# A change to a kernel

A Trainium2 kernel in raw Bass. Each change is traced through the code before it is run; then its result is given, and at the end why.

## The kernel

This version passes the check below. Parts that the changes do not touch are left out, as marked.

~~~python
from contextlib import ExitStack
import numpy as np
import concourse.bass as bass
from concourse import mybir
F32 = mybir.dt.float32
BF16 = mybir.dt.bfloat16
F16 = mybir.dt.float16
I32 = mybir.dt.int32
U32 = mybir.dt.uint32
ALU = mybir.AluOpType
ACT = mybir.ActivationFunctionType
AX = mybir.AxisListType
P = 128
B, S, D = 64, 32, 256
SK = 257
T = B * S
# ... lines 17 to 33 left out
class Count:
    def __init__(self, sem, credit=0, unit=1):
        self.sem, self.credit, self.unit, self.base = sem, credit, unit, 0
    def at(self, n):
        return (n + self.credit + self.base) * self.unit
    def next(self):
        self.base += 1
# ... lines 41 to 49 left out
    def count(self, name, credit=0, unit=1):
        self.counts.append(Count(self.ctx.enter_context(self.nc.semaphore(name)), credit, unit))
        return self.counts[-1]
def group(g):
    return bass.ds(g * TG, TG)
# ... lines 55 to 57 left out
CONST = {"ident": P, "pair": 2 * S, "repeat": 2 * S, "causal": P, "iota": P, "earlier": 16, "before": P, "token": NT, "spare": SLOT_TILES, "sequence": P // S}
def const_table():
# ... lines 60 to 62 left out
    parts = {
# ... lines 64 to 70 left out
        "token": 1 + p + P * np.arange(NT)[None, :],
# ... lines 72 to 74 left out
    return np.concatenate([np.asarray(parts[n], np.float32) for n in CONST], axis=1)
# ... lines 76 to 102 left out
class Boundary:
    def __init__(self, weights, produce=None, project=None, take=None, fetch=None, prepare=None, rows=False, units=0):
        self.plain, self.split = weights
        self.produce, self.project, self.take = produce, project, take
        self.fetch, self.prepare, self.rows, self.units = fetch, prepare, rows, units
def boundary(k, b):
# ... lines 109 to 113 left out
    with ExitStack() as ctx, nc.Block() as block:
# ... lines 115 to 131 left out
        def _(sp):
# ... lines 133 to 138 left out
            if b.rows:
                for t in range(NT):
                    sp.wait_ge(k.l_low.sem, k.l_low.at(t + 1))
                    sp.dma_start(k.n_rows[t * P:(t + 1) * P, :], row[t % 4][:, :, :].rearrange("p x d -> p (x d)")).then_inc(k.l_rows[t % 4].sem, 16)
# ... lines 143 to 179 left out
        def _(act):
# ... lines 181 to 187 left out
            def high(t):
                act.wait_ge(k.l_normed.sem, k.l_normed.at(t + 1))
                act.wait_ge(k.l_turn.sem, k.l_turn.at(t - 3))
                if b.rows and t >= 4:
# ... lines 192 to 272 left out
    for s, n in ((k.l_added, H if b.produce else 0), (k.l_made, H if b.produce else 0), (k.l_stats, NT), (k.l_varied, H), (k.l_std, H), (k.l_inv, H), (k.l_normed, NT), (k.l_high, NT),
                 (k.l_low, NT), (k.l_turn, NT), (k.l_turned, NT), (k.split_loaded, len(b.split)), (k.split_high, len(pieces)), (k.split_done, len(pieces)), (k.plain_loaded, len(b.plain))):
        s.base += n
    if b.rows:
        for q in range(4):
            k.l_rows[q].base += NT // 4
    k.projected.base += G * b.units
    k.p_taken.base += G * b.units
# ... lines 281 to 306 left out
def heads_attention(k, stage):
# ... lines 308 to 329 left out
    with ExitStack() as ctx:
# ... lines 331 to 350 left out
        with nc.Block() as block:
            @block.sync
            def _(sp):
                def fetch(i, p):
                    b = 2 * i + p
                    sp.wait_ge(k.a_centred.sem, k.a_centred.at(b - 1))
                    sp.dma_start(ctx_t[p][:, :, :], k.dram["ctx_t"][bass.ds(b, 1), :, :].rearrange("o (c p) n -> p (o c) n", p=P)).then_inc(k.a_ctx[p].sem, 16)
                    sp.wait_ge(k.a_maskb.sem, k.a_maskb.at(b - 1))
                    for r in range(4):
                        sp.dma_start(mask_i[p][r * S:(r + 1) * S, :], k.dram["mask"][bass.ds(b, 1), :, :].rearrange("o s n -> (o s) n")).then_inc(k.a_mask[p].sem, 16)
# ... lines 361 to 364 left out
            def _(pe):
# ... lines 366 to 387 left out
                def scores(i, p):
# ... lines 389 to 391 left out
                    for c in range(C):
                        for r in range(4):
                            rows = slice(r * S, (r + 1) * S)
                            pe.matmul(ps[c * 64:(c + 1) * 64, SB + r, 0:SK], k.repeat_bf[rows, :], mask_b[p][rows, :], start=True, stop=False)
                    pe.wait_ge(k.a_kcopied.sem, k.a_kcopied.at(b + 1))
                    pe.wait_ge(k.a_qblk.sem, k.a_qblk.at(b + 1))
                    for c in range(C):
                        for r in range(4):
                            rows = slice(r * S, (r + 1) * S)
                            last = pe.matmul(ps[c * 64:(c + 1) * 64, SB + r, 0:SK], q_blk[p][rows, c, :], k_t[p][rows, c, :], start=False, stop=True)
# ... lines 402 to 502 left out
            def _(pool):
                def queries_and_mask(i, p):
# ... lines 505 to 507 left out
                    q = q_t[:, :, bass.ds(b * S, S)].unsqueeze(2).broadcast_to([P, C, 2, S])
# ... lines 509 to 526 left out
            def _(dve):
# ... lines 528 to 557 left out
                def own(i, p):
# ... lines 559 to 561 left out
                    dve.scalar_tensor_tensor(o_half[:, :, :], both[:, :, 0, :], pair[:, 0:1], v_last[:, :, bass.ds(b, 1)].broadcast_to([P, C, S]), ALU.mult, ALU.add).then_inc(k.a_osum.sem, 1)
                    dve.wait_ge(k.a_osum.sem, k.a_osum.at(b + 1))
                    dve.scalar_tensor_tensor(o_t[:, :, bass.ds(b * S, S)], both[:, :, 1, :], pair[:, S:S + 1], o_half[:, :, :], ALU.mult, ALU.add).then_inc(k.a_own.sem, 1)
# ... lines 565 to 708 left out
class Mixture:
    def __init__(self, n, experts, chosen, blocks, width, shared_weight):
        self.n, self.E, self.K, self.blocks, self.width, self.shared_weight = n, experts, chosen, blocks, width, shared_weight
        self.tiles = T * chosen // P + experts - 1
# ... lines 713 to 717 left out
class Routing:
    def __init__(self, k, mix, ctx):
        self.w = k.sb("r_w", [P, mix.K, NT], ctx=ctx)
        self.choice = k.sb("r_choice", [P, NT, 8], ctx=ctx)
        self.token = k.sb("r_token", [P, mix.tiles], I32, ctx=ctx)
        self.dest = k.sb("r_dest", [P, mix.tiles], I32, ctx=ctx)
        self.expert = k.sb("r_expert", [P, mix.tiles], I32, ctx=ctx)
def route(k, mix, wg, wh, wl, scores, choose, r):
    nc, ps, c_ = k.nc, k.ps, k.c
    E, K, NTL = mix.E, mix.K, mix.tiles
    LB, PB, SB = 7, 6, 5
    with ExitStack() as ctx, nc.Block() as block:
# ... lines 730 to 790 left out
        def _(dve):
# ... lines 792 to 852 left out
            for kk in range(K):
                for t in range(NT):
                    u = kk * NT + t
                    dve.wait_ge(k.m_placed.sem, k.m_placed.at(u - 3))
                    dve.tensor_scalar(hot_lo[u % 4][:, :], iota_h[:, :], lo_f[:, kk, t:t + 1], c_["token"][:, t:t + 1], ALU.is_equal, ALU.mult)
# ... lines 858 to 865 left out
            dve.tensor_scalar(r.token[:, :], row_f[:, 0, :], 1.0, 0.0, ALU.subtract, ALU.max).then_inc(k.m_chain.sem, 1)
# ... lines 867 to 870 left out
    for s, n in ((k.m_logits, 1), (k.m_counted, 1),
                 (k.m_prefixed, 1), (k.m_onehot, NT * K), (k.m_placed, NT * K), (k.m_shift, 1), (k.m_expd, 1), (k.t_cast, mix.blocks),
                 (k.t_wlow, mix.blocks), (k.t_raw[0], (mix.blocks + 1) // 2), (k.t_raw[1], mix.blocks // 2)):
        s.base += n
# ... lines 875 to 877 left out
class Experts:
    def __init__(self, k, eng, mix, r, tiles):
        self.k, self.eng, self.mix, self.r, self.tiles = k, eng, mix, r, tiles
        self.known = {}
    def of(self, s):
        if self.r is None:
            return self.mix.E
        if s not in self.known:
            n = min(AT_ONCE, self.tiles - s)
# ... lines 887 to 891 left out
def first_tiles(k, mix, wh, wl, b1, r=None):
    nc, ps = k.nc, k.ps
    shared = r is None
    N = NT if shared else mix.tiles
# ... lines 896 to 898 left out
    with ExitStack() as ctx, nc.Block() as block:
# ... lines 900 to 904 left out
        else:
            y = [k.sb(f"{name}_y{p}", [P, D], ctx=ctx) for p in range(2)]
            rows = [k.sb(f"rows{b}", [P, 2 * D], F16, ctx=ctx) for b in range(4)]
# ... lines 908 to 913 left out
        def _(pe):
            experts = Experts(k, pe, mix, r, N)
            def turn(s):
                pe.wait_ge(k.t_rows[s % 4].sem, k.t_rows[s % 4].at(s // 4 + 1))
                pe.wait_ge(k.t_xcopied.sem, k.t_xcopied.at(s - 1))
                out = ps[:, XB + s % 2, 0:D].bitcast(F16)
                for x in range(2 * C):
                    last = pe.transpose(out[:, x * P:(x + 1) * P], rows[s % 4][:, x * P:(x + 1) * P], k.ident_h[:, :])
                last.then_inc(k.t_trans.sem, 1)
# ... lines 923 to 964 left out
        def _(act):
            experts = Experts(k, act, mix, r, N)
            def silu(s):
                e = experts.of(s)
                for f in range(FC):
# ... lines 970 to 973 left out
                    last = act.activation(h32[n][:, at:at + P], ps[:, UB + 2 * (s % 2) + n, at:at + P], ACT.Silu, scale=1 / (WS * NS), bias=b1[:, bass.ds(e * FC + f, 1)])
# ... lines 975 to 988 left out
                else:
                    act.wait_ge(k.t_down.sem, k.t_down.at(s + 1))
                    if s >= 2:
                        act.wait_ge(k.t_stored[s % 2].sem, k.t_stored[s % 2].at(s // 2))
                    act.activation(y[s % 2][:, :], ps[:, YB + s % 2, 0:D], ACT.Copy, scale=1 / (WS * HS)).then_inc(k.t_ycopied.sem, 1)
        @block.vector
        def _(dve):
            def take(s):
                dve.wait_ge(k.t_trans.sem, k.t_trans.at(s + 1))
                dve.wait_ge(k.t_up.sem, k.t_up.at(2 * (s - 1)))
                dve.tensor_copy(x_s[s % 2][:, :, :, :].rearrange("p x c n -> p (x c n)"), ps[:, XB + s % 2, 0:D].bitcast(F16)).then_inc(k.t_xcopied.sem, 1)
            def split(s):
                dve.wait_ge(k.t_down.sem, k.t_down.at(s - 1))
                for n in range(2):
                    piece = slice(n * HALF, (n + 1) * HALF)
                    h, high, low = h32[n][:, :], hs[s % 2][0][:, piece], hs[s % 2][1][:, piece]
                    dve.wait_ge(k.t_act.sem, k.t_act.at(2 * s + n + 1))
                    dve.tensor_scalar(high, h, HS, None, ALU.mult).then_inc(k.t_high.sem, 1)
                    dve.wait_ge(k.t_high.sem, k.t_high.at(2 * s + n + 1))
                    dve.scalar_tensor_tensor(low, h, HS, high, ALU.mult, ALU.subtract).then_inc(k.t_low.sem, 1)
            def add(s):
                dve.wait_ge(k.t_down.sem, k.t_down.at(s + 1))
                dve.scalar_tensor_tensor(k.x[:, s, :], ps[:, YB + s % 2, 0:D], mix.shared_weight / (WS * HS), k.x[:, s, :], ALU.mult, ALU.add).then_inc(k.t_ycopied.sem, 1)
            def cast_low(q):
                dve.wait_ge(k.t_cast.sem, k.t_cast.at(q + 1))
                dve.scalar_tensor_tensor(wl[:, q, :], raw[q % 2][:, :], WS, wh[:, q, :], ALU.mult, ALU.subtract).then_inc(k.t_wlow.sem, 1)
            if not shared:
                take(0)
                take(1)
                take(2)
            split(0)
            split(1)
            for s in range(N):
                if not shared and s + 3 < N:
                    take(s + 3)
                if s + 2 < N:
                    split(s + 2)
                if shared:
                    add(s)
                    for q in range(s * F, (s + 1) * F):
                        cast_low(q)
        @block.sync
        def _(sp):
            if shared:
                for q in range(N * F):
                    sp.wait_ge(k.t_wlow.sem, k.t_wlow.at(q - 1))
                    sp.dma_start(raw[q % 2][:, :], k.dram[f"m{mix.n}_w"][q, :, :]).then_inc(k.t_raw[q % 2].sem, 16)
        @block.gpsimd
        def _(pool):
            def gather(s):
                pool.wait_ge(k.t_trans.sem, k.t_trans.at(s - 3))
                pool.indirect_dma_start(rows[s % 4][:, :], None, k.n_rows, bass.IndirectOffsetOnAxis(ap=r.token[:, s:s + 1], axis=0)).then_inc(k.t_rows[s % 4].sem, 16)
            def scatter(s):
                pool.wait_ge(k.t_ycopied.sem, k.t_ycopied.at(s + 1))
                pool.indirect_dma_start(k.y_rows, bass.IndirectOffsetOnAxis(ap=r.dest[:, s:s + 1], axis=0), y[s % 2][:, :], None).then_inc(k.t_stored[s % 2].sem, 16)
            if not shared:
                for s in range(4):
                    gather(s)
                for s in range(N):
                    if s + 4 < N:
                        gather(s + 4)
                    scatter(s)
                for p in range(2):
                    pool.wait_ge(k.t_stored[p].sem, k.t_stored[p].at((N + 1 - p) // 2))
    for s in (k.t_down, k.t_ycopied):
        s.base += N
    for s in (k.t_up, k.t_act, k.t_high, k.t_low):
        s.base += 2 * N
    if shared:
        for s in (k.t_cast, k.t_wlow):
            s.base += N * F
        for p in range(2):
            k.t_raw[p].base += N * F // 2
    else:
        for s in (k.t_trans, k.t_xcopied):
            s.base += N
        for p in range(2):
            k.t_stored[p].base += (N + 1 - p) // 2
        for b in range(4):
            k.t_rows[b].base += (N + 3 - b) // 4
# ... lines 1069 to 1075 stand in the diff
    with ExitStack() as ctx, nc.Block() as block:
        h32 = [k.sb(f"h{b}", [P, 2, P], ctx=ctx) for b in range(4)]
        hs = [k.sb(f"hs{b}", [P, 3, P], F16, ctx=ctx) for b in range(4)]
        raw = [k.sb(f"raw{b}", [P, mix.width], ctx=ctx) for b in range(4)]
# ... lines 1080 to 1085 stand in the diff
            return tuple(x_s[u % 4][:, x, :, :] for x in range(2))
        def casts(u):
            return range(2 * u, 2 * u + 2) if u < 2 else range(u + 2, u + 3) if u + 2 < mix.E else ()
        @block.tensor
        def _(pe):
            shared, routed = Experts(k, pe, mix, None, NT), Experts(k, pe, mix, r, mix.tiles)
            def expert(u):
# ... lines 1093 to 1099 stand in the diff
                    last = pe.transpose(out[:, x * P:(x + 1) * P], rows[s % R][:, x * P:(x + 1) * P], k.ident_h[:, :])
                last.then_inc(k.t_trans.sem, 1)
            def ascend(u, j):
                e, x = expert(u), source(u)
                if j == 0:
                    if u >= NT:
                        pe.wait_ge(k.t_xcopied.sem, k.t_xcopied.at(u - NT + 1))
                    if u == NT:
                        pe.wait_ge(k.t_wlow.sem, k.t_wlow.at(mix.E))
                    pe.wait_ge(k.t_low.sem, k.t_low.at(u - 3))
                products = [(w, a, c) for w, a in three((wh, wl), x) for c in range(C)]
                for n, (w, a, c) in enumerate(products):
                    last = pe.matmul(ps[:, UB + u % 4, j * P:(j + 1) * P], at_block(w, e, c * UP + j * P, P), a[:, c, :], start=(n == 0), stop=(n == len(products) - 1))
                if j == 2:
                    last.then_inc(k.t_up.sem, 1)
            def descend(u, j):
                e, out, h = expert(u), ps[:, YB + u % 2, 0:D], hs[u % 4]
                if j == 0:
                    pe.wait_ge(k.t_low.sem, k.t_low.at(u + 1))
                    if u < NT + 2:
                        pe.wait_ge(k.t_added.sem, k.t_added.at(u - 1))
                    else:
                        pe.wait_ge(k.t_ycopied.sem, k.t_ycopied.at(u - NT - 1))
                    pe.matmul(out, h[:, 0, :], at_block(wh, e, DOWN, D), start=True, stop=False)
                    pe.matmul(out, h[:, 1, :], at_block(wh, e, DOWN, D), start=False, stop=False)
                elif j == 1:
                    pe.matmul(out, h[:, 2, :], at_block(wh, e, DOWN + D, D), start=False, stop=False)
                    pe.matmul(out, h[:, 0, :], at_block(wl, e, DOWN, D), start=False, stop=False)
                else:
                    pe.matmul(out, h[0:REST, 2, :], at_block(wl[0:REST, :, :], e, DOWN + D, D), start=False, stop=True).then_inc(k.t_down.sem, 1)
                    routed.done(u - NT)
            for u in range(2):
                for j in range(3):
                    ascend(u, j)
            for u in range(N):
                if NT <= u + 3 < N:
                    turn(u + 3)
                for j in range(3):
                    if u + 2 < N:
                        ascend(u + 2, j)
                    descend(u, j)
        @block.scalar
        def _(act):
            def take(u):
                s = u - NT
                act.wait_ge(k.t_trans.sem, k.t_trans.at(s + 1))
                act.wait_ge(k.t_up.sem, k.t_up.at(u - 3))
                act.activation(x_s[u % 4][:, :, :, :].rearrange("p x c n -> p (x c n)"), ps[:, XB + s % 2, 0:D].bitcast(F16), ACT.Copy).then_inc(k.t_xcopied.sem, 1)
            def silu(u):
                act.wait_ge(k.t_up.sem, k.t_up.at(u + 1))
                act.wait_ge(k.t_low.sem, k.t_low.at(u - 3))
                act.activation(h32[u % 4][:, :, :].rearrange("p j n -> p (j n)"), ps[:, UB + u % 4, 0:2 * P], ACT.Silu, scale=1 / (WS * NS)).then_inc(k.t_act.sem, 1)
            def cast(e):
                act.wait_ge(k.t_raw[e % 4].sem, k.t_raw[e % 4].at(e // 4 + 1))
                act.activation(wh[:, e, :], raw[e % 4][:, :], ACT.Copy, scale=WS).then_inc(k.t_cast.sem, 1)
            def result(u):
                s = u - NT
                act.wait_ge(k.t_down.sem, k.t_down.at(u + 1))
                if s >= 4:
                    act.wait_ge(k.t_stored[s % 4].sem, k.t_stored[s % 4].at(s // 4))
                act.activation(y[s % 4][:, :], ps[:, YB + u % 2, 0:D], ACT.Copy, scale=1 / (WS * HS)).then_inc(k.t_ycopied.sem, 1)
            silu(0)
            silu(1)
            for u in range(N):
                if NT <= u + 3 < N:
                    take(u + 3)
                if u + 2 < N:
                    silu(u + 2)
                for e in casts(u):
                    cast(e)
                if u >= NT:
                    result(u)
        @block.vector
        def _(dve):
            def gate(u):
                h, z = h32[u % 4], hs[u % 4]
                dve.wait_ge(k.t_down.sem, k.t_down.at(u - 3))
                dve.wait_ge(k.t_act.sem, k.t_act.at(u + 1))
                dve.scalar_tensor_tensor(h[:, 0, :], ps[:, UB + u % 4, 2 * P:3 * P], HS / (WS * NS), h[:, 0, :], ALU.mult, ALU.mult)
                dve.scalar_tensor_tensor(h[0:REST, 1, :], ps[REST:P, UB + u % 4, P:2 * P], HS / (WS * NS), h[0:REST, 1, :], ALU.mult, ALU.mult).then_inc(k.t_gated.sem, 1)
                dve.wait_ge(k.t_gated.sem, k.t_gated.at(u + 1))
                dve.tensor_copy(z[:, 0, :], h[:, 0, :])
                dve.tensor_copy(z[0:REST, 2, :], h[0:REST, 1, :]).then_inc(k.t_high.sem, 1)
                dve.wait_ge(k.t_high.sem, k.t_high.at(u + 1))
                dve.tensor_tensor(z[:, 1, :], h[:, 0, :], z[:, 0, :], ALU.subtract)
                dve.tensor_tensor(z[REST:P, 2, :], h[0:REST, 1, :], z[0:REST, 2, :], ALU.subtract).then_inc(k.t_low.sem, 1)
            def add(u):
                dve.wait_ge(k.t_down.sem, k.t_down.at(u + 1))
                dve.scalar_tensor_tensor(k.x[:, u, :], ps[:, YB + u % 2, 0:D], mix.shared_weight / (WS * HS), k.x[:, u, :], ALU.mult, ALU.add).then_inc(k.t_added.sem, 1)
            def cast_low(e):
                dve.wait_ge(k.t_cast.sem, k.t_cast.at(e + 1))
                dve.scalar_tensor_tensor(wl[:, e, :], raw[e % 4][:, :], WS, wh[:, e, :], ALU.mult, ALU.subtract).then_inc(k.t_wlow.sem, 1)
            gate(0)
            gate(1)
            for u in range(N):
                if u + 2 < N:
                    gate(u + 2)
                if u < NT:
                    add(u)
                for e in casts(u):
                    cast_low(e)
        @block.sync
        def _(sp):
            for e in range(mix.E):
                sp.wait_ge(k.t_wlow.sem, k.t_wlow.at(e - 3))
                sp.dma_start(raw[e % 4][:, :], k.dram[f"m{mix.n}_w"][e, :, :]).then_inc(k.t_raw[e % 4].sem, 16)
        @block.gpsimd
# ... lines 1207 to 1221 stand in the diff
    for s in (k.t_up, k.t_act, k.t_gated, k.t_high, k.t_low, k.t_down):
        s.base += N
    k.t_added.base += NT
    for s in (k.t_cast, k.t_wlow):
        s.base += mix.E
    for s in (k.t_trans, k.t_xcopied, k.t_ycopied):
        s.base += mix.tiles
# ... lines 1229 to 1236 stand in the diff
    CB = 4
    with ExitStack() as ctx, nc.Block() as block:
        y = [k.sb(f"c_y{p}", [P, K, D], ctx=ctx) for p in range(4)]
        if biases is not None:
            cw_t = k.sb("cw_t", [E + 1, T], ctx=ctx)
            hot = k.sb("cw_hot", [P, K, NT, E], ctx=ctx)
            cw = k.sb("cw", [P, NT, E + 1], ctx=ctx)
        @block.sync
        def _(sp):
            chosen = k.y_rows[0:K * T, :].rearrange("(k t p) d -> t p k d", k=K, p=P)
            def store(t):
                sp.wait_ge(k.g_added.sem, k.g_added.at(t + 1))
                sp.dma_start(out[t * P:(t + 1) * P, :], k.x[:, t, :]).then_inc(k.out_stored.sem, 16)
            for t in range(NT):
                sp.wait_ge(k.g_added.sem, k.g_added.at(t - 3))
                sp.dma_start(y[t % 4][:, :, :], chosen[t]).then_inc(k.g_load[t % 4].sem, 16)
                if out is not None and t >= 4:
                    store(t - 4)
            if fetch is not None:
                fetch(sp)
            if out is not None:
                for t in range(NT - 4, NT):
                    store(t)
                sp.wait_ge(k.out_stored.sem, k.out_stored.at(NT))
        if biases is not None:
            @block.tensor
            def _(pe):
                pe.wait_ge(k.m_cw.sem, k.m_cw.at(1))
                for t in range(NT):
                    last = pe.transpose(ps[0:E + 1, t // 4, (t % 4) * P:(t % 4 + 1) * P], cw[:, t, :], c_["ident"])
                last.then_inc(k.m_cwt.sem, 1)
                pe.wait_ge(k.g_weights.sem, k.g_weights.at(1))
                for s in range(NT // 2):
                    pe.wait_ge(k.g_based.sem, k.g_based.at(s - 3))
                    for t in (2 * s, 2 * s + 1):
                        last = pe.matmul(ps[:, CB + s % 4, t % 2 * D:(t % 2 + 1) * D], cw_t[:, t * P:(t + 1) * P], biases[:, :], start=True, stop=True)
                    last.then_inc(k.g_biased.sem, 1)
        @block.vector
        def _(dve):
            if biases is not None:
                dve.memset(cw[:, :, E:E + 1], mix.shared_weight)
                for n in range(K):
                    last = dve.tensor_tensor(hot[:, n, :, :], c_["iota"][:, 0:E].unsqueeze(1).broadcast_to([P, NT, E]), r.choice[:, :, n:n + 1].broadcast_to([P, NT, E]), ALU.is_equal)
                last.then_inc(k.m_chain.sem, 1)
                dve.wait_ge(k.m_chain.sem, k.m_chain.next())
                for n in range(K):
                    last = dve.tensor_tensor(hot[:, n, :, :], hot[:, n, :, :], r.w[:, n, :].unsqueeze(2).broadcast_to([P, NT, E]), ALU.mult)
                last.then_inc(k.m_chain.sem, 1)
                dve.wait_ge(k.m_chain.sem, k.m_chain.next())
                dve.tensor_tensor(cw[:, :, 0:E], hot[:, 0, :, :], hot[:, 1, :, :], ALU.add).then_inc(k.m_cw.sem, 1)
                dve.wait_ge(k.m_cwt.sem, k.m_cwt.at(1))
                dve.tensor_copy(cw_t[:, :].rearrange("e (g n) -> e g n", g=G), ps[0:E + 1, 0:G, :]).then_inc(k.g_weights.sem, 1)
            for t in range(0, NT, 2):
                pair = (t, t + 1)
                if biases is not None:
                    both = k.x[:, t:t + 2, :].rearrange("p t d -> p (t d)")
                    dve.wait_ge(k.g_biased.sem, k.g_biased.at(t // 2 + 1))
                    dve.tensor_tensor(both, both, ps[:, CB + t // 2 % 4, :], ALU.add).then_inc(k.g_based.sem, 1)
                    dve.wait_ge(k.g_based.sem, k.g_based.at(t // 2 + 1))
                for n in range(K):
                    for q in pair:
                        if n == 0:
                            dve.wait_ge(k.g_load[q % 4].sem, k.g_load[q % 4].at(q // 4 + 1))
                        else:
                            dve.wait_ge(k.g_part.sem, k.g_part.at((K - 1) * t + 2 * n - 1 + (q - t)))
                        last = dve.scalar_tensor_tensor(k.x[:, q, :], y[q % 4][:, n, :], r.w[:, n, q:q + 1], k.x[:, q, :], ALU.mult, ALU.add)
                        last.then_inc((k.g_part if n < K - 1 else k.g_added).sem, 1)
    k.g_added.base += NT
    k.g_part.base += (K - 1) * NT
    if biases is not None:
        for s, n in ((k.m_cw, 1), (k.m_cwt, 1), (k.g_weights, 1), (k.g_biased, NT // 2), (k.g_based, NT // 2)):
            s.base += n
    for p in range(4):
        k.g_load[p].base += NT // 4
def at_block(w, q, lo, n):
    size = 2 * w.shape[2]
    octets = w[:, :, :].rearrange("p q n -> p (q n)").bitcast(mybir.dt.uint8)
    return octets[:, bass.ds(q * size + 2 * lo, 2 * n)].bitcast(F16)
def stage_first_mixture_and_attentions(k):
    nc, ps = k.nc, k.ps
    mix = MIX0
    with ExitStack() as stage:
# ... lines 1319 to 1322 left out
        boundary(k, Boundary(weights, rows=True))
# ... lines 1324 to 1363 left out
class Ring:
    SLOTS = 5
    def __init__(self, k, ctx):
        self.k = k
        self.turned = k.sb("b_ctx_t", [P, self.SLOTS, QB, C, SK], ctx=ctx)
        self.rows = k.sb("b_ctx", [P, self.SLOTS, QB, 2, D], ctx=ctx)
# ... lines 1370 to 1373 left out
    def fetch_rows(self, eng, n):
        k, a = self.k, n % self.SLOTS
        rows = k.dram["ctx"][n * QB:(n + 1) * QB, :, :]
        for r in range(2):
            eng.dma_start(self.rows[:, a, :, r, :], rows[:, r * P:(r + 1) * P, :].rearrange("j p d -> p j d")).then_inc(k.b_ctx[a].sem, 16)
        eng.dma_start(self.last[:, a, :], rows[:, 2 * P:SK, :].rearrange("j o d -> j (o d)")).then_inc(k.b_ctx[a].sem, 16)
QB = 4
# ... lines 1381 to 1398 left out
def single_attention(k, stage, qp_t, ring, combine_with):
# ... lines 1400 to 1439 left out
    with ExitStack() as ctx:
# ... lines 1441 to 1452 left out
        with nc.Block() as block:
# ... lines 1454 to 1465 left out
            def _(pe):
# ... lines 1467 to 1483 left out
                def weigh(n):
# ... lines 1485 to 1489 left out
                    for r in range(2):
                        for j in range(QB):
                            last = pe.matmul(ps[j * S:(j + 1) * S, OB + p, 0:D], p_t[p][:, r, j * S:(j + 1) * S], ring.rows[:, a, j, r, :],
# ... lines 1493 to 1681 left out
def stage_second_mixture(k):
    nc, ps = k.nc, k.ps
    mix = MIX1
    with ExitStack() as stage:
        r = Routing(k, mix, stage)
        weights = stage_weights(k, stage, ["L1_ffn_gate_bias"], ["L1_ffn_gate_w_t"])
        boundary(k, Boundary(weights, rows=True))
# ... lines 1689 to 1692 left out
        combine(k, mix, r, out=k.dram["out"])
# ... lines 1694 to 1763 left out
def build(nc, dram):
    with ExitStack() as ctx:
# ... lines 1766 to 1769 left out
        k.n_h, k.n_l = k.n[:, 0, :, :], k.n[:, 1, :, :]
        k.consts = k.sb("consts_sb", [P, sum(CONST.values())])
        k.c, at = {}, 0
        for name, n in CONST.items():
            k.c[name] = k.consts[:, at:at + n]
            at += n
        k.ones_row = k.sb("ones_row", [1, SK])
        k.ones_h = k.sb("ones_h", [P, P], F16)
        k.eps = k.sb("eps", [P, 1])
        k.ident_h = k.sb("ident_h", [P, P], F16)
        k.before_h = k.sb("before_h", [P, P], F16)
        k.ident_bf = k.sb("ident_bf", [P, P], BF16)
        k.repeat_bf = k.sb("repeat_bf", [P, 2 * S], BF16)
        k.causal_bf = k.sb("causal_bf", [P, P], BF16)
        k.w = {}
        k.entered = 0
        k.n_rows = nc.dram_tensor("n_rows", [T, 2 * D], F16, kind="Internal").ap()
        k.y_rows = nc.dram_tensor("y_rows", [K1 * T + SLOT_TILES * P, D], F32, kind="Internal").ap()
        k.l_made = k.count("l_made")
        k.l_added = k.count("l_added", 2)
        k.l_stats = k.count("l_stats")
        k.l_varied = k.count("l_varied")
        k.l_std = k.count("l_std")
        k.l_inv = k.count("l_inv")
        k.l_normed = k.count("l_normed")
        k.l_high = k.count("l_high")
        k.l_low = k.count("l_low")
        k.l_turn = k.count("l_turn", 4)
        k.l_turned = k.count("l_turned", 2)
        k.split_high = k.count("split_high")
        k.split_done = k.count("split_done")
        k.projected = k.count("projected")
        k.p_taken = k.count("p_taken", 4)
        k.ident_ready = k.count("ident_ready")
        k.r_biased = k.count("r_biased")
        k.c_biased = k.count("c_biased")
        k.g_weights = k.count("g_weights")
        k.g_biased = k.count("g_biased")
        k.g_based = k.count("g_based", 4)
        k.a_keys_done = k.count("a_keys_done", 2)
        k.a_kproj = k.count("a_kproj")
        k.a_kcopied = k.count("a_kcopied", 1)
        k.a_vcopied = k.count("a_vcopied", 1)
        k.a_qblk = k.count("a_qblk")
        k.a_maskb = k.count("a_maskb", 2)
        k.a_ptcopied = k.count("a_ptcopied", 2)
        k.a_scored = k.count("a_scored", 2)
        k.a_normed = k.count("a_normed", 2)
        k.a_pt = k.count("a_pt", 4)
        k.a_own = k.count("a_own", 2)
        k.a_out = k.count("a_out", 2)
        k.a_max = k.count("a_max")
        k.a_exp = k.count("a_exp", 4)
        k.a_inv = k.count("a_inv")
        k.a_centred = k.count("a_centred", 2)
        k.a_high = k.count("a_high")
        k.a_low = k.count("a_low", 2)
        k.a_osum = k.count("a_osum")
        k.a_vlast = k.count("a_vlast")
        k.a_vtaken = k.count("a_vtaken")
        k.a_split = k.count("a_split")
        k.r_proj = k.count("r_proj")
        k.r_added = k.count("r_added", 1)
        k.r_scan = k.count("r_scan", 2)
        k.r_out = k.count("r_out", 1)
        k.r_init = k.count("r_init")
        k.r_valued = k.count("r_valued")
        k.r_sig = k.count("r_sig", 2)
        k.r_floor = k.count("r_floor")
        k.r_sum = k.count("r_sum")
        k.r_inv = k.count("r_inv")
        k.r_gates = k.count("r_gates")
        k.r_first = k.count("r_first")
        k.m_chain = k.count("m_chain")
        k.m_logits = k.count("m_logits")
        k.m_counted = k.count("m_counted")
        k.m_prefixed = k.count("m_prefixed")
        k.m_onehot = k.count("m_onehot", 2)
        k.m_placed = k.count("m_placed", 4)
        k.m_shift = k.count("m_shift")
# ... lines 1850 to 1856 stand in the diff
        k.t_high = k.count("t_high", 2)
        k.t_low = k.count("t_low", 4)
        k.t_down = k.count("t_down", 4)
        k.t_ycopied = k.count("t_ycopied", 2)
        k.t_added = k.count("t_added", 2)
        k.t_cast = k.count("t_cast", 2)
        k.t_wlow = k.count("t_wlow", 4)
        k.t_gated = k.count("t_gated")
        k.g_added = k.count("g_added", 8)
        k.g_part = k.count("g_part")
        k.b_scored = k.count("b_scored", 4)
        k.b_out = k.count("b_out", 4)
        k.b_exp = k.count("b_exp", 3)
        k.b_normed = k.count("b_normed", 3)
        k.b_tcopied = k.count("b_tcopied", 2)
        k.b_trans = k.count("b_trans", 2)
        k.b_taken = k.count("b_taken", 2)
        k.b_ocopied = k.count("b_ocopied", 2)
        k.b_oturned = k.count("b_oturned", 2)
        k.b_max = k.count("b_max")
        k.b_inv = k.count("b_inv")
        k.c_valued = k.count("c_valued")
        k.c_top = k.count("c_top")
        k.c_scored = k.count("c_scored")
        k.c_vcopied = k.count("c_vcopied", 2)
        k.c_exp = k.count("c_exp", 3)
        k.c_normed = k.count("c_normed", 3)
        k.c_tcopied = k.count("c_tcopied", 2)
        k.c_trans = k.count("c_trans", 3)
        k.c_taken = k.count("c_taken", 2)
        k.c_out = k.count("c_out", 4)
        k.c_max = k.count("c_max")
        k.c_inv = k.count("c_inv")
        k.consts_loaded = k.count("consts_loaded", unit=16)
        k.plain_loaded = k.count("plain_loaded", unit=16)
        k.split_loaded = k.count("split_loaded", unit=16)
        k.out_stored = k.count("out_stored", unit=16)
        k.a_last = k.count("a_last", unit=16)
        k.m_bias = k.count("m_bias", unit=16)
        k.a_ctx = [k.count(f"a_ctx{p}", unit=16) for p in range(2)]
        k.a_mask = [k.count(f"a_mask{p}", unit=16) for p in range(2)]
        k.t_raw = [k.count(f"t_raw{p}", unit=16) for p in range(4)]
        k.l_rows = [k.count(f"l_rows{p}", unit=16) for p in range(4)]
        k.b_ctx_t = [k.count(f"b_ctx_t{p}", unit=16) for p in range(Ring.SLOTS)]
        k.b_ctx = [k.count(f"b_ctx{p}", unit=16) for p in range(Ring.SLOTS)]
        k.g_load = [k.count(f"g_load{p}", unit=16) for p in range(4)]
        k.t_rows = [k.count(f"t_rows{p}", unit=16) for p in range(8)]
        k.t_stored = [k.count(f"t_stored{p}", unit=16) for p in range(4)]
        k.x_loaded = [k.count(f"x_loaded{g}", unit=16) for g in range(G)]
        start(k)
        stages = [stage_heads_and_recurrence, stage_first_mixture_and_attentions, stage_second_mixture]
        for s in STAGES:
            k.stage = stages[s].__name__
            k.first = s == STAGES[0]
            stages[s](k)
def columns(a):
    return np.ascontiguousarray(a.reshape(-1, P).T)
def lay_out(i):
    T_ = np.transpose
    a = {
        "x": i["x"].reshape(T, D), "consts": const_table(),
        "ctx_t": T_(i["ctx_1024"], (0, 2, 1)), "ctx_last_t": i["ctx_1024"][:, SK - 1, :].T, "ctx": i["ctx_1024"], "mask": i["mask_BxSxS2_ik1"],
        "L0_xattn_wq_t": i["L0_xattn_wq"].T, "L0_xattn_wk_t": i["L0_xattn_wk"].T, "L0_xattn_wv_t": i["L0_xattn_wv"].T,
        "L0_xattn_wout_t": i["L0_xattn_w_out"].T,
        "L0_attn_W1": i["L0_attn_W1"], "L0_attn_W2": i["L0_attn_W2"], "L0_ffn_Wg": i["L0_ffn_Wg"],
        "L1_xattn_wq": i["L1_xattn_wq"], "L1_xattn_wk_t": i["L1_xattn_wk"].T, "L1_xattn_wv": i["L1_xattn_wv"],
        "L1_attn_Wq_t": i["L1_attn_Wq"].T, "L1_attn_Wk_t": i["L1_attn_Wk"].T, "L1_attn_Wv_t": i["L1_attn_Wv"].T,
        "L1_ffn_gate_w_t": i["L1_ffn_gate_w"].T,
        "L1_ffn_gate_bias": np.broadcast_to(i["L1_ffn_gate_bias"][None, :], (P, E1)),
    }
    for n in ["L0_attn_b1", "L0_attn_init_h", "L1_xattn_bq", "L1_xattn_bk", "L1_attn_bq", "L1_attn_bk"]:
        a[n] = columns(i[n])
    for n in ["L0_attn_b2", "L1_xattn_bv", "L1_attn_bv"]:
        a[n] = np.broadcast_to(i[n][None, :], (P, D))
    w1 = np.concatenate([i["L0_ffn_W1"], i["L0_ffn_Ws1"][None]]).reshape(E0 + 1, C, P, F0)
    w2 = np.concatenate([i["L0_ffn_W2"], i["L0_ffn_Ws2"][None]]).reshape(E0 + 1, 2, F0 // P // 2, P, D)
    w2 = T_(w2, (0, 1, 3, 2, 4)).reshape(E0 + 1, 2, P, F0)
    a["m0_w"] = np.concatenate([w1, w2], axis=1).reshape(-1, P, F0)
    a["m0_b1"] = columns(np.concatenate([i["L0_ffn_b1"], i["L0_ffn_bs1"][None]]))
    a["m0_b2"] = np.concatenate([i["L0_ffn_b2"], i["L0_ffn_bs2"][None]])
    gate, up, down = (np.concatenate([i[f"L1_ffn_{n}"], i[f"L1_ffn_{m}"][None]]) for n, m in (("w1", "ws1"), ("w3", "ws3"), ("w2", "ws2")))
    gate, up, down = (T_(w, (0, 2, 1)) for w in (gate, up, down))
    ascent = np.concatenate([gate[:, :, 0:P], gate[:, :, P:I1], up[:, :, P:I1], up[:, :, 0:P]], axis=2)
    ascent = T_(ascent.reshape(E1 + 1, C, P, 3 * P), (0, 2, 1, 3)).reshape(E1 + 1, P, C * 3 * P)
    rest = down[:, P:I1, :]
    a["m1_w"] = np.concatenate([ascent, down[:, 0:P, :], np.concatenate([rest, rest], axis=1)], axis=2)
    return {n: np.ascontiguousarray(v) for n, v in a.items()}
def kernel(**inputs):
# ... lines 1945 to 1948 left out
    dram = {n: nc.dram_tensor(f"in_{n}", a.shape, mybir.dt.from_np(a.dtype), kind="ExternalInput").ap() for n, a in arrays.items()}
    dram["out"] = nc.dram_tensor("out_0_dram", [T, D], F32, kind="ExternalOutput").ap()
# ... lines 1951 to 1953 left out
~~~

## The check

Each version is built for the chip and then run in the instruction-level simulator with its race detector on. The run must end, and the outputs must be finite and agree with the reference within bounds. A version can fail by a data race, a semaphore race, a deadlock, NaN or inf, wrong values, a read of memory that it has not written, or a refusal by the build. The simulator fills memory that was never written with NaN and refuses most reads of bytes that still belong to an earlier tile. The race detector takes semaphore waits and drains, with what follows from them, as order. Queue order serves between TensorE's matmuls and transposes, except in the row-tile case below; on another engine it does not order a compute instruction's write after an earlier compute instruction's read, whatever the distance. It also counts as data races, when nothing orders them, two engines on one PSUM bank and 32-partition quadrant, reads included; two matmuls from different row tiles of one tiling mode into one bank and quadrant; and two Pool instructions in which different Q7 cores both read or both write the same 16 partitions, the cores being counted from each operand's start partition. A wait on an engine's compute instruction covers its earlier compute instructions. Most reads of SBUF or PSUM bytes last written under another tensor's name are refused, padding included.

## Change 1, to the kernel above

~~~diff
--- before.py
+++ after.py
@@ -1069,7 +1069,7 @@
 def second_tiles(k, mix, wh, wl, r):
     nc, ps = k.nc, k.ps
     N = NT + mix.tiles
-    R = 8
+    R = 32
     UB, YB, XB = 0, 4, 6
     UP, DOWN = 3 * P, C * 3 * P
     REST = I1 - P
@@ -1080,6 +1080,8 @@
         y = [k.sb(f"y{b}", [P, D], ctx=ctx) for b in range(4)]
         rows = [k.sb(f"rows{b}", [P, 2 * D], F16, ctx=ctx) for b in range(R)]
         x_s = [k.sb(f"x_s{b}", [P, 2, C, P], F16, ctx=ctx) for b in range(4)]
+        def loads(batch):
+            return sum(min(4, mix.tiles - 4 * n) for n in range(batch % 8, batch + 1, 8))
         def source(u):
             if u < NT:
                 return tuple(n[:, :, u * P:(u + 1) * P] for n in (k.n_h, k.n_l))
@@ -1093,7 +1095,7 @@
                 return shared.of(u) if u < NT else routed.of(u - NT)
             def turn(u):
                 s = u - NT
-                pe.wait_ge(k.t_rows[s % R].sem, k.t_rows[s % R].at(s // R + 1))
+                pe.wait_ge(k.t_rows[s // 4 % 8].sem, k.t_rows[s // 4 % 8].at(loads(s // 4)))
                 pe.wait_ge(k.t_xcopied.sem, k.t_xcopied.at(s - 1))
                 out = ps[:, XB + s % 2, 0:D].bitcast(F16)
                 for x in range(2 * C):
@@ -1207,15 +1209,15 @@
         def _(pool):
             def gather(s):
                 pool.wait_ge(k.t_trans.sem, k.t_trans.at(s - R + 1))
-                pool.indirect_dma_start(rows[s % R][:, :], None, k.n_rows, bass.IndirectOffsetOnAxis(ap=r.token[:, s:s + 1], axis=0)).then_inc(k.t_rows[s % R].sem, 16)
+                pool.indirect_dma_start(rows[s % R][:, :], None, k.n_rows, bass.IndirectOffsetOnAxis(ap=r.token[:, s:s + 1], axis=0)).then_inc(k.t_rows[s // 4 % 8].sem, 16)
             def scatter(s):
                 pool.wait_ge(k.t_ycopied.sem, k.t_ycopied.at(s + 1))
                 pool.indirect_dma_start(k.y_rows, bass.IndirectOffsetOnAxis(ap=r.dest[:, s:s + 1], axis=0), y[s % 4][:, :], None).then_inc(k.t_stored[s % 4].sem, 16)
-            for s in range(R - 2):
-                gather(s)
+            gathered = 0
             for s in range(mix.tiles):
-                if s + R - 2 < mix.tiles:
-                    gather(s + R - 2)
+                while gathered < min(R - 4 + (mix.tiles - R + 4) * (s + 1) // (mix.tiles - 12), mix.tiles):
+                    gather(gathered)
+                    gathered += 1
                 scatter(s)
             for b in range(4):
                 pool.wait_ge(k.t_stored[b].sem, k.t_stored[b].at((mix.tiles + 3 - b) // 4))
@@ -1229,8 +1231,8 @@
     for b in range(4):
         k.t_raw[b].base += mix.E // 4
         k.t_stored[b].base += (mix.tiles + 3 - b) // 4
-    for b in range(R):
-        k.t_rows[b].base += (mix.tiles + R - 1 - b) // R
+    for s in range(mix.tiles):
+        k.t_rows[s // 4 % 8].base += 1
 def combine(k, mix, r, biases=None, fetch=None, out=None):
     nc, ps, c_ = k.nc, k.ps, k.c
     E, K = mix.E, mix.K
@@ -1850,7 +1852,7 @@
         k.m_expd = k.count("m_expd")
         k.m_cw = k.count("m_cw")
         k.m_cwt = k.count("m_cwt")
-        k.t_trans = k.count("t_trans", 8)
+        k.t_trans = k.count("t_trans", 32)
         k.t_xcopied = k.count("t_xcopied", 2)
         k.t_up = k.count("t_up", 4)
         k.t_act = k.count("t_act")
~~~

### Trace

1. The hunks in order.
 - `R = 8` becomes `R = 32`: the `rows` list in `second_tiles` grows to 32 buffers of [P, 512] F16, 1024 bytes per partition each.
 - A new helper `loads(batch)` sums the sizes of batches `batch % 8`, plus 8, plus 16, and so on.
 - `turn` waits on `t_rows[s // 4 % 8]` at `loads(s // 4)` instead of one semaphore per slot.
 - `gather` increments `t_rows[s // 4 % 8]`. The prologue of six gathers goes, and a `while` loop paces gathers against scatters.
 - The base update of `t_rows` counts tile by tile.
 - The credit of `t_trans` goes from 8 to 32.

2. Slots. `rows[s % R]` is written by gather(s) and read by turn(s), and both use R = 32. gather(s) waits `k.t_trans.at(s - R + 1)`, which is at(s - 31). Transposes 0 to s - 32 must then be complete, and s - 32 is the previous user of that slot. The increment sits on the last transpose of the turn, and a wait on an engine's compute instruction covers its earlier compute instructions. Slot reuse is ordered.

3. Credit. For s = 0 the count is -31, and `at` gives -31 + 32 + base = base + 1. A credit of 31 keeps every such wait met at the start, so 32 is enough. The code that applies credits is left out, but 8 in the old scheme served at(-7) in the same way. Other users of `t_trans` go through `at` too: `first_tiles` has at(s - 3) and at(s + 1), and the ACT `take` has at(s + 1). They shift by the credit alike. All meanings are preserved.

4. Batch counts. Batch 0 holds tiles 0 to 3 on semaphore 0, with loads(0) = 4, a wait of base·16 + 64. Batch 8 holds tiles 32 to 35 on semaphore 0, with loads(8) = 8. A last short batch is taken care of by `min(4, mix.tiles - 4 * n)`: with 47 tiles, batch 11 has 3, so loads(11) = 4 + 3 = 7 on semaphore 3. The end update adds 1 per tile to the same semaphore, 7 for that one. The counts agree. Bases left by `first_tiles` on semaphores 0 to 3 enter through `at`.

5. Can a partial sum of increments pass the wait? Four gathers in flight share one semaphore. The Trainium skill's DMA page warns that two DMAs in flight on one semaphore make an intermediate value meaningless. Here turn(0) waits for all 64, which is the sum of every DMA issued on that semaphore so far, unless batch 8 could be in flight too. gather(32) waits at(1), meaning transpose 0 is done, and transpose 0 itself waited for all of batch 0. No increment of batch 8 can therefore stand in for one of batch 0. For batch n generally, gather(4n + 32) waits for transpose 4n, whose wait had the full batch n.

6. Are turns 1 to 3 waiting on 64 while batch 8 increments the same semaphore? The pacing formula is 28 + (t - 28)(s + 1) // (t - 12), with t the tile count. For t above 28 the ratio is under 1, so before scatter(s) at most 28 + s gathers are issued. gather(x) thus has s at least x - 27. For x = 4n + 32, s is at least 4n + 5, and Pool has already waited in scatter(4n + 4). That needs result(4n + 4), hence descend(NT + 4n + 4), and in the PE loop turn(4n + 7) precedes that descend. All four turns of batch n, with their waits, are behind the first increment of batch n + 8. No wait is left beside a later increment.

7. Does the batched wait deadlock? PE issues turn(s + 3) at iteration u = NT + s, before descend(u). scatter(s) therefore needs turn(s + 3), which needs its whole batch: tiles up to 4·((s + 3) // 4) + 3, at most s + 6. So gathered must be at least min(s + 7, t) before scatter(s).
 - First trip: s = 0 gives 28 + (t - 28) // (t - 12) = 28. Tiles 0 to 27 are issued, and 4 are needed.
 - Middle with t = 47: s = 17 gives 28 + 19·18 // 35 = 28 + 9 = 37; turn(20) needs tiles to 23.
 - At s = t - 13 the formula gives 28 + t - 28 = t. All are issued, and turn(t - 10) is far behind.
 In between, the margin falls from 28 - 1 towards 12 along a line, so gathered is at least s + 13 up to that point. After it, `min(..., mix.tiles)` holds t. The need of s + 7 is always met.

8. Do the gathers themselves block Pool? Before scatter(s), the last gather is at most 27 + s, which needs transpose s - 5. scatter(s - 1) already required turn(s + 2). Such a wait is met. ACT `result(s)` waits `t_stored` for scatter(s - 4), which is issued before any gather in trip s. No cycle forms. For t below 28 the formula would exceed or equal t up to s = t - 13, since it falls from 28 to t there, and `min` clamps it. `mix.tiles` is 16·chosen + experts - 1; the constants of MIX1 are left out, but the divisor t - 12 is positive for any chosen of 1 or more.

9. Does every tile get gathered, once and in order? `gathered` is local to `_`, starts at 0, and is bumped after each call; the last trips have a target of t. The number of increments per semaphore agrees with step 4. The tail waits on `t_stored` are untouched.

10. Data contents. Each gather fills a whole [P, 512] buffer, and the transposes read all four 128-column blocks after the full batch. New buffers `rows8` to `rows31` are written under their own names before their first read. The offsets `r.token[:, s:s + 1]` are the same as before, so the rows are the same. PSUM banks XB + s % 2 keep their `t_xcopied.at(s - 1)` wait.

11. Descriptors. Up to about 28 gathers may be outstanding on the Pool queue. Each has 128 rows, about 3584 pairs, or 56 KiB per side. The skill's DMA page puts each ring on 16 partitions, and the carveout is 16 KiB per partition, 256 KiB. That does not overflow.

12. Space grows by 24 KiB per partition. Known parts: `x` 16 KiB; `n` 16; constants about 3; `raw` 20; `h32` 4; `hs` 3; `y` 4; `x_s` 4; `rows` 32. That is about 102 KiB. `wh` and `wl` at 1280 F16 columns take 5 KiB per expert: 17 blocks would be 85 KiB, some 187 in all, with small tables on top. The skill's SBUF page gives about 208 KiB usable. E1 and lines 1689 to 1692 are left out, so the total is not exact, but 16 experts (the width of `earlier`) would leave room.

13. Weighing. No ordering or counting fault appears. The riskiest new access is the shared semaphore of four gathers, closed by `at(loads(s // 4))` asking for the full sum together with gather's wait on `t_trans`. The pacing loop keeps at least the batch that PE needs ahead of each scatter. The residual doubt is the unseen SBUF total. The forecast is a pass.

Verdict before the run: it passes the check (chance of passing: 88 in 100).

### Result

The version passed the check.

## Why change 1 passed

A near version deadlocked:

~~~text
DeadlockException: Deadlock detected!
simulate(): machine quiescent with 11 timeline(s) still parked — deadlock:
  Core 0: ACT waits for PE, PE waits for PL, PL waits for ACT.
  The program has branches, so an instruction said to be still to come may never run.
  Core 0: ACT is stuck at I-28087 (EventSemaphore, just before kernel.py:1149): t_trans (Sem165) is 139 and must be >= 140. PE I-26529 (Matmult, kernel.py:1102) would add 1, but comes 4 instructions after I-26525, where PE is stuck; 10 more instructions would add to it.
[cut]
~~~

From that version to this one:

~~~diff
--- before.py
+++ after.py
@@ -1216,5 +1216,5 @@
             gathered = 0
             for s in range(mix.tiles):
-                while gathered < min(R - 4 + (mix.tiles - R + 4) * (s + 1) // mix.tiles, mix.tiles):
+                while gathered < min(R - 4 + (mix.tiles - R + 4) * (s + 1) // (mix.tiles - 12), mix.tiles):
                     gather(gathered)
                     gathered += 1
~~~

The change is easiest to break in the pacing of Pool. `turn` now waits for a whole batch, `at(loads(s // 4))`. PE issues `turn(s + 3)` before the descend of tile s, and `scatter(s)` waits for that tile's `t_ycopied`. So before `scatter(s)` Pool must have issued 4·((s + 3) // 4) + 4 gathers, at most s + 7, capped at `mix.tiles`. This rule comes from the code.

With divisor `mix.tiles - 12` the target is at least s + 13 until it reaches `mix.tiles` at s = `mix.tiles` - 13, so the batch is always issued.

With divisor `mix.tiles` the lead over s + 1 shrinks to nothing at the last trip. For an illustrative 47 tiles (not run), s = 37 gives 28 + 15 = 43 gathers, while `turn(40)` needs 44. The message shows that ring: ACT parked on `t_trans` at 139 of 140 (likely in `take`), PE stuck at I-26525, four instructions before the transpose that would increment it (likely on `t_rows`, since PE waits for PL), and PL waiting for ACT, likely in `scatter` on `t_ycopied`. The two versions differ only in that divisor.

Semaphore sharing also holds: `gather(4n + 32)` follows `scatter(4n + 4)`, behind which all four turns of batch n have waited.

On a chip. No chip run of this version is shown, and a pass in the simulator leaves that open.

The trace in hindsight. The forecast was right. Step 7 decided it, by comparing gathers issued with the batch that `turn(s + 3)` needs; step 5 closed the semaphore race.

Step 7 has false words: "So gathered must be at least min(s + 7, t)". The exact need is 4·((s + 3) // 4) + 4, capped at t, which lies between s + 4 and s + 7; at s = 0 it is 4. The bound is sufficient, so the conclusion stands.

Step 12 guessed 16 experts from the width of `earlier`, with E1 and stage lines left out; the pass settles that the build found space. Step 3 relied on left-out credit code; the run ended, which settles that wait.

To carry over. When waits on gathered tiles are grouped into batches, check up to the last trips that the issuing queue's lookahead, less the tiles already drained, still covers the whole batch the consumer needs before the next drain can finish.
